# A change to a kernel

A Trainium2 kernel in raw Bass for eight cores. Each change is traced through the code before it is run; then its result is given, and at the end why.

## The inputs

From the reference program:

~~~python
kernel_name = 'mk_conv_seq_d4_conv_nchw192_r4_0d51c8'
~~~

The reference program's inputs, by name, type and shape, before any split over the cores:

~~~text
x: float32 [8, 48, 16, 16]
L0_conv_norm1_g: float32 [48]
L0_conv_norm1_b: float32 [48]
L0_conv_qkv_w: float32 [144, 48]
L0_conv_qkv_b: float32 [144]
L0_conv_proj_w: float32 [48, 48]
L0_conv_proj_b: float32 [48]
L0_conv_rpb_table: float32 [225, 6]
L0_conv_temperature: float32 [6, 1, 1]
L0_conv_norm2_g: float32 [48]
L0_conv_norm2_b: float32 [48]
L0_conv_fc1_w: float32 [192, 48]
L0_conv_fc1_b: float32 [192]
L0_conv_fc2_w: float32 [48, 192]
L0_conv_fc2_b: float32 [48]
L1_conv_gamma: float32 [48]
L1_conv_beta: float32 [48]
L1_conv_w_qkv: float32 [144, 48]
L1_conv_w_dw: float32 [144, 1, 3, 3]
L1_conv_b_dw: float32 [144]
L1_conv_w_proj: float32 [48, 48]
L1_conv_temperature: float32 [8, 1, 1]
L2_conv_x_proj_weight: float32 [4, 38, 48]
L2_conv_dt_projs_weight: float32 [4, 48, 6]
L2_conv_dt_projs_bias: float32 [4, 48]
L2_conv_A_logs: float32 [192, 16]
L2_conv_Ds: float32 [192]
L2_conv_ln_g: float32 [1, 48, 1, 1]
L2_conv_ln_b: float32 [1, 48, 1, 1]
L3_conv_norm1_g: float32 [48]
L3_conv_norm1_b: float32 [48]
L3_conv_w_sed: float32 [16, 48, 48]
L3_conv_proj_w: float32 [48, 48]
L3_conv_proj_b: float32 [48]
L3_conv_norm2_g: float32 [48]
L3_conv_norm2_b: float32 [48]
L3_conv_fc1_w: float32 [48, 192]
L3_conv_fc1_b: float32 [192]
L3_conv_fc2_w: float32 [192, 48]
L3_conv_fc2_b: float32 [48]
~~~

## The kernel

This version passes the check below. Parts that the changes do not touch are left out, as marked.

~~~python
from contextlib import ExitStack
import numpy as np
import concourse.bass as bass
import concourse.mybir as mybir
F32 = mybir.dt.float32
F32R = mybir.dt.float32r
BF16 = mybir.dt.bfloat16
I32 = mybir.dt.int32
ALU = mybir.AluOpType
ACT = mybir.ActivationFunctionType
AX = mybir.AxisListType
CORES = 8
C = 48
SIDE = 16
TOK = SIDE * SIDE
HT = TOK // 2
HB = 64
R = HB + C
ONE = C
EPS = 1e-5
WS = 8
WT = WS * WS
# ... lines 23 to 25 left out
AVW = 2 * D0 + 2
TOPK_DROP = 100.0
HID = 4 * C
HM = 64
# ... lines 30 to 33 left out
PROWS = SIDE + 2
QKV = 3 * C
TAP_PARTS = [((dy, 0), (dy, 2)) for dy in range(3)] + [((0, 1), (1, 1)), ((2, 1), None)]
TAP_AT = [(0, dy) for dy in range(3)] + [(1, 0), (1, 2)]
NTP = len(TAP_PARTS)
QPLACE = (slice(0, 3), slice(3, 6, 2), slice(4, 5))
KPLACE = (slice(2, 5), slice(0, 6, 5), slice(1, 2))
NPLACE = 6 * D1
SIDE_AT = H1 * HB
SHIFT = KPLACE[0].start * D1
NST, RDT, KDIR = 16, 6, 4
DB = 8
EB = C // DB
CB = 2
NCB = EB // CB
NCHUNK = KDIR * NCB
POS = 16
NWIN = TOK // POS
JP = POS // 2
POOL_JP = 3
DVE_JP = JP - POOL_JP
SIGNED_ORDER = (0, 5, 1, 2, 6, 3, 4, 7)
def column_map(parts):
    at, out = 0, {}
    for name, n in parts:
        out[name] = (at, n)
        at += n
    return out, at
GROUPS = {
# ... lines 63 to 74 left out
ROWS = {g: RDT + 1 if g == "step" else 128 for g in GROUPS}
MAPS = {g: column_map(parts) for g, parts in GROUPS.items()}
PLACE = {name: (g, *MAPS[g][0][name]) for g, parts in GROUPS.items() for name, _ in parts}
GAMMAS = ("a_g1", "a_g2", "b_g", "c_g", "d_g1", "d_g2")
def build(nc, drams, out):
    ctx = ExitStack()
    with ctx:
        def sb(name, shape, dt=F32):
            return ctx.enter_context(nc.sbuf_tensor(name, shape, dt))
        def sem(name):
            return ctx.enter_context(nc.semaphore(name))
# ... lines 86 to 88 left out
        def w(name, rows=slice(0, R), part=0, n=None):
            g, at, size = PLACE[name]
            n = size if n is None else n
            return tiles[g][rows, at + part * n:at + (part + 1) * n]
        ident = w("ident", all_rows)
# ... lines 94 to 174 left out
        NB = 4
# ... lines 176 to 186 left out
        bank = [ctx.enter_context(nc.psum_tensor(f"bank{i}", [128, 512], F32)) for i in range(8)]
        S = {name: sem(name) for name in (
# ... lines 189 to 194 left out
            "spread_act spread_dve v1_copied s1_mm s1_max mx_hi mx_mid less_mm less_copied s2_mm exp1 av1_mm v1_zeroed v1_ones "
            "av1_copied sums_mm rden1_set normed1 proj1_mm l1_out wd_mm wd_set z_mm xdup_mm xdup_set bc_mm bc_copied z_abs z_relu "
            "z_exp z_kept z_lost z_log z_sum ln_one_set delta_set du_set late_lost late_sum delta_late du_late dl_up dl_done dl_rep "
            "du_rep decay_set drive_set state_set weighed_set last_weighed y_mm img3_dve img3_act img3_pool signed_dve signed_pool "
            "sed_mm sed_gelu proj3_mm fc1b_mm gelu3 fc2b_mm out_set "
        ).split()}
        N = {n: sem(f"norm_{n}") for n in "cent sq var root root2 unit step scaled out".split()}
        class Norm:
            def __init__(self, number, cent, var, width=HT):
                self.at, self.cent, self.var = number + 1, bank[cent][0:R, 0:width], bank[var][0:R, 0:width]
                self.n = slice(0, width)
                self.gamma = halved[:, number:number + 1]
                self.centred = (S["y_mm"], NCHUNK) if number == 3 else (N["cent"], number + (number < 3))
        Y, DL_BANK, DU_BANK = 1, (6, 2, 3), (7, 0)
        NDL = len(DL_BANK)
        norm0, norm0b, norm1 = Norm(0, 0, 1), Norm(1, 0, 1), Norm(2, 0, 1)
        norm2, norm3, norm3b = Norm(3, Y, 0), Norm(4, 2, 3), Norm(5, 6, 7)
        def norm_variance(pe, n):
            pe.wait_ge(N["sq"], n.at)
            pe.matmul(n.var, w("avg"), sq[:, n.n], start=True, stop=True).then_inc(N["var"], 1)
        def norm_scalar(act, n, squares=True):
            if squares:
                act.wait_ge(*n.centred)
                act.activation(sq[:, n.n], n.cent, ACT.Square).then_inc(N["sq"], 1)
            act.wait_ge(N["var"], n.at)
            act.activation(root[:, n.n], n.var, ACT.Abs_reciprocal_sqrt, bias=w("eps")).then_inc(N["root"], 1)
            act.wait_ge(N["root"], n.at)
            act.activation(root2[:, n.n], root[:, n.n], ACT.Square).then_inc(N["root2"], 1)
        def norm_squares(dve, n):
            dve.wait_ge(*n.centred)
            dve.tensor_copy(cent_sb[:, n.n], n.cent).then_inc(S["cent_copied"], 1)
            dve.wait_ge(S["cent_copied"], 1)
            dve.tensor_tensor(sq[:, n.n], n.cent, cent_sb[:, n.n], ALU.mult).then_inc(N["sq"], 1)
        def norm_vector(dve, n):
            dve.wait_ge(N["root"], n.at)
            dve.tensor_tensor(unit[:, n.n], n.cent, root[:, n.n], ALU.mult).then_inc(N["unit"], 1)
            dve.wait_ge(N["root2"], n.at)
            dve.scalar_tensor_tensor(out=step[:, n.n], in0=n.var, scalar=EPS, in1=root2[:, n.n],
                                     op0=ALU.add, op1=ALU.mult).then_inc(N["step"], 1)
            dve.wait_ge(N["unit"], n.at)
            dve.wait_ge(N["step"], n.at)
            dve.scalar_tensor_tensor(out=scaled[:, n.n], in0=step[:, n.n], scalar=-3.0, in1=unit[:, n.n],
                                     op0=ALU.add, op1=ALU.mult).then_inc(N["scaled"], 1)
            dve.wait_ge(N["scaled"], n.at)
        def norm_out(dve, n, dst, beta):
            norm_vector(dve, n)
            dve.tensor_scalar(dst, scaled[:, n.n], n.gamma, w(beta), ALU.mult, ALU.add).then_inc(N["out"], 1)
        KEYS_FIRST = (1, 0)
        def own_cols(t):
            return slice(t * HT, (t + 1) * HT)
        def heads(ap):
            return ap.rearrange("p (h m) -> p h m", h=H0)
        def by_window(ap):
            return ap.rearrange("p (j r c) -> p r j c", j=2, r=WS)
        def by_row(ap):
            return ap.rearrange("p (r j c) -> p r j c", j=2, r=WS)
        def transposed(ap):
            return ap.rearrange("p (h w) -> p w h", h=SIDE)
        def tap_view(part, m):
            copy, dy = TAP_AT[part]
            at = dy * SIDE + m * HT
            return xp[tap_rows(part), copy, at:at + HT]
        def tap_rows(part):
            return slice(0, R) if TAP_PARTS[part][1] else slice(0, C)
        def place_image(half, copy, upper):
            dy, dx = ((1, 1), (1, -1)) [upper] if copy == 0 else ((1, 0), (0, 0))[upper]
            at = (half * WS + dy) * SIDE
            dst = xp[half_rows[upper], copy, at:at + HT].rearrange("p (r w) -> p r w", w=SIDE)
            src = scaled[half_rows[half], 0:HT].rearrange("p (r w) -> p r w", w=SIDE)
            return dst[:, :, max(dx, 0):SIDE + min(dx, 0)], src[:, :, max(-dx, 0):SIDE - max(dx, 0)]
        def skewed(m):
            at = m * 2 * SIDE_AT
            return wide[:, at:at + 2 * (SIDE_AT + SHIFT)].rearrange("p (s x) -> p s x", s=2)[:, :, 0:SIDE_AT] \
                .rearrange("p s (h x) -> p s h x", h=H1)[:, :, :, QPLACE[0].start * D1:QPLACE[0].stop * D1]
        def placed(m, side, place):
            at = (2 * m + side) * SIDE_AT
            return wide[:, at:at + SIDE_AT].rearrange("p (h x) -> p h x", h=H1)[:, :, 0:NPLACE].rearrange("p h (n d) -> p h n d", d=D1)[:, :, place, :]
        def pair_block(m, side, hp):
            at = (2 * m + side) * SIDE_AT + hp * 128
            return wide[:, at:at + 128]
        def q_at(h):
            return qk_st[h % 2 * HB:(h % 2 + 1) * HB, h // 2, 0, :]
        def q_less_at(h):
            return q_less[h % 2 * HB:(h % 2 + 1) * HB, h // 2, :]
        def k_at(h):
            return qk_st[h % 2 * HB:(h % 2 + 1) * HB, h // 2, 1, :]
        def by_head(ap):
            return ap.rearrange("p (s h d) -> p s h d", s=2, h=H1)
        S2_BANK = (1, 2, 3)
        AV1, LESS = 4, 0
        def v1_cells(m, ones):
            first, width, n = ((0, HB + D1, D1), (C, HB + 1, 1))[ones]
            return v1[:, m, first:first + H1 * width].rearrange("p (h x) -> p h x", x=width)[:, :, 0:n]
        def chunk(n):
            return n // NCB, n % NCB
        NSHARED = 2
        def decay_at(n):
            return bank[DL_BANK[n % NDL]]
        def reset_column(n):
            return TOK - (n // NCB >= 2)
        def weigh_states(engine, n, part=slice(0, CB)):
            return engine.tensor_tensor(weighed[:, n % NB, part, :], state[:, n % NB, part, :],
                                        rep[:, n // NCB, 1, :].unsqueeze(1).to_broadcast([128, part.stop - part.start, TOK]), ALU.mult)
        def of_parity(src, z, by_column):
            return src.rearrange("p (w h) -> p h w", w=SIDE)[:, :, z::2] if by_column else src[:, z::2]
        MIX_DVE, MIX_ACT, MIX_POOL = ((0, 0), (1, 0)), ((0, 1),), ((1, 1),)
        def place_mix(z, upper):
            dst = xn3[half_rows[upper], :, :].rearrange("p (a b z) n -> p z b a n", a=4, b=2)[:, 1 - z if upper else z]
            return dst, scaled[half_rows[z], 0:HT].rearrange("p (b a n) -> p b a n", b=2, a=4)
        def slots(jp, k3):
            j = 2 * jp
            half = (k3 ^ (j >> 3)) * (POS // 2)
            v = signed[:, jp, half:half + POS // 2, :].rearrange("p (a b z) n -> p a b (z n)", a=2, b=2)
            return v[:, ::-1 if j >> 2 & 1 else 1, ::-1 if j >> 1 & 1 else 1, :]
        def numbers(side):
            return wide[:, 0:4 * SIDE_AT].rearrange("p (m s h x) -> p m s h x", m=2, s=2, h=H1)[:, :, side, :, NPLACE:NPLACE + 2]
        FILLS = (
# ... lines 312 to 314 left out
        NZERO = len(FILLS)
        IMG_DVE = ((0, 0, 0), (1, 0, 0), (0, 0, 1), (1, 0, 1))
        IMG_ACT = ((0, 1, 0), (1, 1, 0))
        IMG_POOL = ((0, 1, 1), (1, 1, 1))
        block = ctx.enter_context(nc.Block())
        @block.sync
        def _(sync):
            for g in ("first", "qk", "window", "conv", "step", "scan", "mix"):
                sync.dma_start(tiles[g][:, :], drams[g]).then_inc(S[f"{g}_in"], 16)
            sync.wait_ge(S["out_set"], 1)
            sync.dma_start(out, o_sb[:, :]).then_inc(S["out_stored"], 16)
            sync.wait_ge(S["out_stored"], 16)
        @block.tensor
        def _(pe):
            def keep_clock(products, free):
                for _ in range(products):
                    pe.matmul(bank[free][:, :], idle[:, :], idle[:, :].unsqueeze(1).to_broadcast([128, 4, 128]), start=True, stop=True)
# ... lines 332 to 338 left out
            def shift(beta):
                return w(beta).to_broadcast([R, HT])
# ... lines 341 to 367 left out
            for biased in range(2):
# ... lines 369 to 372 left out
                for t in range(2):
                    o = bank[5 + t if not biased else (2, 4)[t]]
                    if biased:
                        pe.matmul(o[:, 0:S0W], ident, w("a_rpb", all_rows), start=True, stop=False)
# ... lines 377 to 383 left out
            pe.matmul(bank[1][0:R, R:2 * R], w("d_wpT"), w("centre"), start=True, stop=True).then_inc(S["fold_mm"], 1)
            for m in range(HB3):
                mm = pe.matmul(bank[3][:, m * R:(m + 1) * R], w("a_w2T", part=m, n=128), w("centre"), start=True, stop=True)
            mm.then_inc(S["fold_mm"], 1)
            for t in range(2):
                keep_clock((14, 2)[t], 0)
                if t:
                    pe.wait_ge(S["folded"], 3)
                pe.wait_ge(S["prob_exp"], t + 1)
                for hp in range(HP0):
                    mm = pe.transpose(bank[(7, 0)[t]][:, hp * 128:(hp + 1) * 128], prob0[:, t, hp * 128:(hp + 1) * 128], ident)
                mm.then_inc(S["prob_T"], 1)
            for t in range(2):
                keep_clock(1, 3)
                pe.wait_ge(S["prob_Tc"], t + 1)
                for u in range(2):
                    for hp in range(HP0):
                        mm = pe.matmul(bank[(1, 3)[t]][u * WT:(u + 1) * WT, hp * AVW:(hp + 1) * AVW],
                                       probT0[:, t, hp * 128 + u * WT:hp * 128 + (u + 1) * WT], vj[:, u, t, hp, :], start=True, stop=True)
                mm.then_inc(S["av_mm"], 1)
            pe.wait_ge(S["xnb_set"], 1)
            pe.matmul(norm0b.cent, w("centre"), xnb[:, :], start=True, stop=False)
            keep_clock(2, 7)
            pe.wait_ge(S["av_normed"], 2)
            pe.transpose(bank[5][0:R, 0:HT], on0[:, :], ident).then_inc(S["o_T"], 1)
            keep_clock(2, 7)
            pe.wait_ge(S["o_copied"], 1)
            pe.matmul(norm0b.cent, a_wp_c[:, :], ao0[:, :], start=False, stop=True).then_inc(N["cent"], 1)
            pe.matmul(bank[6][0:R, 0:HT], w("a_wp"), ao0[:, :], start=True, stop=True).then_inc(S["proj_mm"], 1)
            keep_clock(1, 7)
            norm_variance(pe, norm0b)
            for m in range(HB3):
                pe.matmul(bank[2][:, m * HT:(m + 1) * HT], w("a_w1", part=m, n=128), shift("a_b2"), start=m == 0, stop=False)
            keep_clock(2, 7)
            pe.wait_ge(S["a_w1_set"], 1)
            pe.wait_ge(N["scaled"], 2)
            for m in range(HB3):
                mm = pe.matmul(bank[2][:, m * HT:(m + 1) * HT], a_w1_g[:, m * 128:(m + 1) * 128], scaled[:, 0:HT], start=False, stop=m == HB3 - 1)
            mm.then_inc(S["fc1_mm"], 1)
            pe.wait_ge(S["x2b_set"], 1)
            pe.matmul(norm1.cent, w("centre"), by_window(x2b[:, :]), start=True, stop=False)
            keep_clock(2, 7)
            pe.wait_ge(S["gelu_set"], 1)
            for m in range(HB3):
                mm = pe.matmul(norm1.cent, a_w2_c[:, m * R:(m + 1) * R], by_window(hid[:, m * HT:(m + 1) * HT]), start=False, stop=m == HB3 - 1)
            mm.then_inc(N["cent"], 1)
            for m in range(HB3):
                mm = pe.matmul(bank[5][0:R, 0:HT], w("a_w2", all_rows, m, R), by_window(hid[:, m * HT:(m + 1) * HT]), start=m == 0, stop=m == HB3 - 1)
            mm.then_inc(S["fc2_mm"], 1)
            norm_variance(pe, norm1)
            keep_clock(9, 7)
            pe.wait_ge(S["wc_set"], 1)
            pe.wait_ge(S["bias_t_set"], 1)
            for m in range(2):
                pe.matmul(bank[2 + m][:, 0:QKV], one_row[:, :], bias_t[:, :], start=True, stop=False)
            keep_clock(2, 6)
            pe.wait_ge(S["img_dve"], len(IMG_DVE))
            pe.wait_ge(S["img_act"], len(IMG_ACT))
            pe.wait_ge(S["img_pool"], len(IMG_POOL))
            for m in range(2):
                for part in range(NTP):
                    mm = pe.matmul(bank[2 + m][:, 0:QKV], tap_view(part, m), wc[tap_rows(part), part, :], start=False, stop=part == NTP - 1)
                mm.then_inc(S["conv_mm"], 1)
            keep_clock(3, 0)
            pe.wait_ge(S["ident_b_set"], 1)
            for m in range(2):
                pe.wait_ge(S["k_ones"], 1)
                pe.wait_ge(S["split3"], m + 1)
                for hp in range(HP1):
                    for side in range(2):
                        at = (side * 2 + m) * 64
                        mm = pe.transpose(bank[4 + hp][:, at:at + 64].bitcast(BF16), pair_block(m, side, hp), ident_b[:, :])
                    if m:
                        mm.then_inc(S["spread_mm"], 1)
            for h in range(H1):
                if h == 0:
                    pe.wait_ge(S["spread_dve"], 1)
                elif h == 2:
                    pe.wait_ge(S["v1_copied"], 2)
                    pe.wait_ge(S["spread_act"], 1)
                elif h >= 4:
                    pe.wait_ge(S["spread_act"], max(h // 2, h - 4))
                for n in range(2):
                    mm = pe.matmul(bank[h][:, n * TOK:(n + 1) * TOK], q_at(h)[:, n * 128:(n + 1) * 128], k_at(h), start=True, stop=True)
                mm.then_inc(S["s1_mm"], 1)
            def weigh(h):
                pe.wait_ge(S["exp1"], h + 1)
                if h == 0:
                    pe.wait_ge(S["v1_ones"], 2)
                    pe.wait_ge(S["s1_max"], AV1 + 1)
                for m in range(2):
                    for n in range(2):
                        mm = pe.matmul(bank[AV1][n * HB:(n + 1) * HB, 0:HT], v1[:, m, h * HB:(h + 1) * HB], prob1[:, h % 3, m, n * HT:(n + 1) * HT],
                                       start=h == 0 and m == 0, stop=h == H1 - 1 and m == 1)
                mm.then_inc(S["av1_mm"], 1)
            def less_maximum(g):
                pe.wait_ge(S["mx_mid"], g + 1)
                if g:
                    pe.wait_ge(S["less_copied"], g)
                for m in range(2):
                    at = (2 * g + m) * 64
                    mm = pe.transpose(bank[LESS][:, at:at + 64].bitcast(BF16), pair_block(m, 0, g), ident_b[:, :])
                mm.then_inc(S["less_mm"], 1)
            for h in range(H1):
                if h % HG1 == 0:
                    g = h // HG1
                    if h == 0:
                        less_maximum(0)
                        keep_clock(2, S2_BANK[0])
                    pe.wait_ge(S["less_copied"], g + 1)
                if h < 3:
                    pe.wait_ge(S["s1_max"], S2_BANK[h] + 1)
                else:
                    pe.wait_ge(S["exp1"], h - 2)
                for m in range(2):
                    mm = pe.matmul(bank[S2_BANK[h % 3]][:, m * TOK:(m + 1) * TOK], k_at(h)[:, m * 128:(m + 1) * 128], q_less_at(h), start=True, stop=True)
                mm.then_inc(S["s2_mm"], 1)
                if h == 1:
                    less_maximum(1)
                    keep_clock(2, S2_BANK[2])
                elif h in (3, 5):
                    less_maximum(h // HG1 + 1)
                if 2 <= h < H1 - HG1:
                    weigh(h - 2)
            for h in range(H1 - HG1 - 2, H1):
                weigh(h)
            pe.wait_ge(S["s1_max"], H1)
            keep_clock(2, 6)
            pe.wait_ge(S["av1_copied"], 1)
            pe.matmul(bank[5][0:R, 0:HT], w("headrep", all_rows), av1[:, :], start=True, stop=True).then_inc(S["sums_mm"], 1)
            keep_clock(4, 6)
            pe.wait_ge(S["normed1"], 1)
            pe.matmul(bank[7][0:R, 0:HT], w("b_wp"), on1[:, :], start=True, stop=True).then_inc(S["proj1_mm"], 1)
            def step_sizes(pair):
                for half in range(2):
                    mm = pe.matmul(bank[pair][0:R, half * HT:(half + 1) * HT], wdt[:, half, pair, 0:R], xb[:, :], start=True, stop=True)
                mm.then_inc(S["z_mm"], 1)
            def replicate_bc(d):
                for which in range(2):
                    for half in range(2):
                        at = which * TOK + half * HT
                        mm = pe.matmul(bank[2 + d][:, at:at + HT], wrep[:, (2 * half + which) * KDIR + d, :, :].rearrange("p a n -> p (a n)"),
                                       xb[:, :], start=True, stop=True)
                mm.then_inc(S["bc_mm"], 1)
            keep_clock(3, 6)
            pe.wait_ge(S["l1_out"], 1)
            step_sizes(0)
            for half in range(2):
                mm = pe.matmul(bank[7][0:R, half * HT:(half + 1) * HT], w("doubler", part=half, n=R), xb[:, :], start=True, stop=True)
            mm.then_inc(S["xdup_mm"], 1)
            pe.wait_ge(S["wrep_set"], 1)
            step_sizes(1)
            for d in range(KDIR):
                replicate_bc(d)
            def replicate(n):
                d, q = chunk(n)
                for which in range(2):
                    if q == 0:
                        pe.wait_ge(S["dl_done"], 2 * d + which + 1)
                    if which:
                        if n >= 2:
                            pe.wait_ge(S["drive_set"], n - 1)
                        else:
                            pe.wait_ge(S[("xdup_set", "z_relu")[n]], 1)
                    elif n >= NDL:
                        pe.wait_ge(S["state_set"], n - NDL + 1)
                    elif n:
                        pe.wait_ge(S["bc_copied"], n)
                    to = bank[DU_BANK[n % 2]] if which else decay_at(n)
                    for i in range(CB):
                        e = q * CB + i
                        mm = pe.matmul(to[:, i * TOK:(i + 1) * TOK], selr[:, e * 128:(e + 1) * 128],
                                       (dl_hl, du_hl)[which][:, d, :], start=True, stop=True)
                    if not which:
                        at = reset_column(n)
                        mm = pe.matmul(to[:, at:at + 1], idle[:, :], idle[:, 0:1], start=True, stop=True)
                    mm.then_inc(S[("dl_rep", "du_rep")[which]], 1)
            def sum_states(n):
                d, q = chunk(n)
                pe.wait_ge(S["weighed_set"], n + 1)
                for i in range(CB):
                    if i and n >= NCHUNK - NSHARED:
                        pe.wait_ge(S["last_weighed"], n - (NCHUNK - NSHARED) + 1)
                    for z in range(2):
                        mm = pe.matmul(bank[Y][z * HB:(z + 1) * HB, 0:HT], w("selc", all_rows, q * CB + i, HB), of_parity(weighed[:, n % NB, i, :], z, d % 2),
                                       start=False, stop=n == NCHUNK - 1 and i == CB - 1)
                mm.then_inc(S["y_mm"], 1)
            pe.wait_ge(S["selr_set"], 1)
            replicate(0)
            replicate(1)
            pe.wait_ge(S["z_relu"], 2)
            pe.wait_ge(S["skip_set"], 1)
            keep_clock(2, Y)
            for z in range(2):
                for half in range(2):
                    own = slice(half * HT // 2, (half + 1) * HT // 2)
                    pe.matmul(bank[Y][z * HB:(z + 1) * HB, own], skip[:, half * HB:(half + 1) * HB], xb[:, z::2], start=half == 0, stop=False)
            for n in range(NCHUNK):
                if n + 2 < NCHUNK:
                    replicate(n + 2)
                if n >= 2:
                    sum_states(n - 2)
            sum_states(NCHUNK - 2)
            sum_states(NCHUNK - 1)
            keep_clock(1, 2)
            norm_variance(pe, norm2)
            pe.matmul(norm3.cent, w("centre"), shift("c_b"), start=True, stop=False)
            keep_clock(7, 4)
            pe.wait_ge(S["centre_set"], 1)
            pe.wait_ge(N["scaled"], 4)
            for b in range(2):
                mm = pe.matmul(bank[2][0:R, b * HT // 2:(b + 1) * HT // 2], centre_g[:, :],
                               scaled[:, 0:HT].rearrange("p (i a j b) -> p b a i j", i=4, a=4, j=4)[:, b], start=False, stop=b == 1)
            mm.then_inc(N["cent"], 1)
            keep_clock(1, 4)
            norm_variance(pe, norm3)
            keep_clock(4, 4)
            pe.wait_ge(N["out"], 2)
            for to, half_weights in ((bank[5], lambda z: ident[0:R, z * HB:(z + 1) * HB]), (bank[6], lambda z: w("centre2", part=z, n=HB))):
                for high in range(2):
                    for z in range(2):
                        for b in range(2):
                            pe.matmul(to[high * HB:(high + 1) * HB, 0:HT].rearrange("p (a b z n) -> p b z a n", a=2, b=2, z=2)[:, b, z], half_weights(z),
                                      xc[:, :].rearrange("p (i h a j b) -> p h b a i j", i=4, h=2, a=2, j=4)[:, high, b], start=z == 0 and b == 0, stop=False)
            keep_clock(4, 7)
            pe.wait_ge(S["mix_in"], 16)
            for jp in SIGNED_ORDER:
                if jp < DVE_JP:
                    pe.wait_ge(S["signed_dve"], jp + 1)
                else:
                    pe.wait_ge(S["signed_pool"], jp - DVE_JP + 1)
                for k3 in range(2):
                    mm = pe.matmul(bank[4][k3 * HB:(k3 + 1) * HB, 0:HT], w("wsed", part=jp, n=HB), slots(jp, k3), start=jp == SIGNED_ORDER[0], stop=jp == SIGNED_ORDER[-1])
            mm.then_inc(S["sed_mm"], 1)
            keep_clock(1, 2)
            pe.wait_ge(S["sed_gelu"], 1)
            pe.matmul(norm3b.cent, d_wp_c[:, :], z3[:, :], start=False, stop=True).then_inc(N["cent"], 1)
            pe.matmul(bank[5][0:R, 0:HT], w("d_wp"), z3[:, :], start=False, stop=True).then_inc(S["proj3_mm"], 1)
            keep_clock(1, 2)
            norm_variance(pe, norm3b)
            for m in range(HB3):
                pe.matmul(bank[0][:, m * HT:(m + 1) * HT], w("d_w1", part=m, n=128), shift("d_b2"), start=m == 0, stop=False)
            keep_clock(2, 2)
            pe.wait_ge(S["d_w1_set"], 1)
            pe.wait_ge(N["scaled"], 6)
            for m in range(HB3):
                mm = pe.matmul(bank[0][:, m * HT:(m + 1) * HT], d_w1_g[:, m * 128:(m + 1) * 128], scaled[:, 0:HT], start=False, stop=m == HB3 - 1)
            mm.then_inc(S["fc1b_mm"], 1)
            keep_clock(3, 2)
            pe.wait_ge(S["gelu3"], 1)
            for m in range(HB3):
                mm = pe.matmul(bank[1][0:R, 0:HT], w("d_w2", all_rows, m, R), hid3[:, m * HT:(m + 1) * HT], start=m == 0, stop=m == HB3 - 1)
            mm.then_inc(S["fc2b_mm"], 1)
        @block.scalar
        def _(act):
            act.preload_act_table(ACT.Abs_reciprocal_sqrt)
            act.wait_ge(S["first_in"], 16)
            norm_scalar(act, norm0)
            for i, t in enumerate(KEYS_FIRST):
                act.wait_ge(S["qk_mm"], i + 1)
                act.activation(qk_sq[:, own_cols(t)], bank[2 + 4 * t][0:R, 0:HT], ACT.Square).then_inc(S["qk_squared"], 1)
            for i, t in enumerate(KEYS_FIRST):
                act.wait_ge(S["len_floor"], i + 1)
                act.activation(qk_root[:, own_cols(t)], qk_len[:, own_cols(t)], ACT.Abs_reciprocal_sqrt).then_inc(S["len_root"], 1)
                act.wait_ge(S["len_root"], i + 1)
                act.activation(qk_root2[:, own_cols(t)], qk_root[:, own_cols(t)], ACT.Square).then_inc(S["len_root2"], 1)
            act.wait_ge(S["tmask_set"], 1)
            act.wait_ge(S["qk_normed"], 1)
            for h in (4, 5):
                a = act.activation(kx[:, h, :], qk_n[:, HT:TOK], ACT.Copy, scale=tmask[:, h:h + 1])
            a.then_inc(S["kx_odd"], 1)
            act.wait_ge(S["v_mm"], 1)
            act.wait_ge(S["zeroed"], 3)
            act.activation(vj[:, :, :, :, :].rearrange("p u t h d -> p (u t h) d")[:, :, 0:2 * D0],
                           bank[4][:, 0:4 * C].rearrange("p (g d) -> p g d", d=2 * D0), ACT.Copy).then_inc(S["v_copied"], 1)
            act.preload_act_table_set("natural_log_exp_and_others")
            act.wait_ge(S["wd_mm"], 1)
            act.activation(wdt[:, :, :, :].rearrange("p a b n -> p (a b n)"), bank[0][0:R, :], ACT.Copy).then_inc(S["wd_set"], 1)
            act.wait_ge(S["window_in"], 16)
            act.activation(ident_b[:, :], ident, ACT.Copy).then_inc(S["ident_b_set"], 1)
            act.wait_ge(S["scan_in"], 16)
            act.activation(a_col[:, :], w("c_alog", all_rows), ACT.Exp).then_inc(S["a_exp"], 1)
            act.wait_ge(S["zeroed"], NZERO)
            act.activation(ln_one[:, :], on1[0:R, 0:1], ACT.Ln, bias=1.0).then_inc(S["ln_one_set"], 1)
            act.wait_ge(S["fold_mm"], 1)
            act.activation(a_wp_c[:, :], bank[1][0:R, 0:R], ACT.Copy).then_inc(S["folded"], 1)
            act.activation(d_wp_c[:, :], bank[1][0:R, R:2 * R], ACT.Copy).then_inc(S["folded"], 1)
            act.wait_ge(S["fold_mm"], 2)
            act.activation(a_w2_c[:, :], bank[3][:, 0:HB3 * R], ACT.Copy).then_inc(S["folded"], 1)
            for t in range(2):
                act.wait_ge(S["row_max"], t + 1)
                if t == 0:
                    for h in range(H0):
                        a = act.activation(prob0[:, t, h * WT:(h + 1) * WT], logit[:, t, h, :], ACT.Exp, bias=nmx0[:, t, h:h + 1])
                    a.then_inc(S["prob_exp"], 1)
                else:
                    act.wait_ge(S["logit_less"], 1)
                    act.activation(prob0[:, t, :], logit[:, t, :, :].rearrange("p h m -> p (h m)"), ACT.Exp).then_inc(S["prob_exp"], 1)
            for t in range(2):
                act.wait_ge(S["prob_T"], t + 1)
                act.activation(probT0[:, t, :], bank[(7, 0)[t]][:, 0:S0W], ACT.Copy).then_inc(S["prob_Tc"], 1)
            act.preload_act_table(ACT.Abs_reciprocal_sqrt)
            act.wait_ge(S["o_T"], 1)
            act.activation(ao0[:, :], bank[5][0:R, 0:HT], ACT.Copy).then_inc(S["o_copied"], 1)
            norm_scalar(act, norm0b)
            act.preload_act_table(ACT.Gelu)
            act.wait_ge(S["fc1_mm"], 1)
            act.activation(hid[:, :], bank[2][:, 0:HB3 * HT], ACT.Gelu).then_inc(S["gelu_set"], 1)
            act.preload_act_table(ACT.Abs_reciprocal_sqrt)
            norm_scalar(act, norm1)
            act.wait_ge(S["conv_in"], 16)
            act.wait_ge(N["scaled"], 3)
            for half, copy, upper in IMG_ACT:
                dst, src = place_image(half, copy, upper)
                act.activation(dst, src, ACT.Identity, scale=halved[half_rows[half], 2:3], bias=w("b_b", half_rows[half])).then_inc(S["img_act"], 1)
            act.preload_act_table_set("natural_log_exp_and_others")
            for m in range(2):
                act.wait_ge(S["conv_mm"], m + 1)
                act.activation(skewed(m).rearrange("p s h (n d) -> p s h n d", d=D1),
                               by_head(bank[2 + m][:, 0:2 * C]).unsqueeze(3).to_broadcast([128, 2, H1, 3, D1]), ACT.Copy).then_inc(S["split1"], 1)
                act.wait_ge(S["res1"], m + 1)
                act.activation(placed(m, 0, QPLACE[1]), by_head(cres[:, m, :])[:, 0].unsqueeze(2).to_broadcast([128, H1, 2, D1]), ACT.Copy).then_inc(S["split2_q"], 1)
            act.wait_ge(S["v1_zeroed"], 1)
            for m in range(2):
                act.activation(v1_cells(m, 0), bank[2 + m][:, 2 * C:QKV].rearrange("p (h d) -> p h d", d=D1), ACT.Copy).then_inc(S["v1_copied"], 1)
            for hp in range(1, HP1):
                act.wait_ge(S["spread_mm"], hp + 1)
                act.activation(qk_st[:, hp, :, :].rearrange("p s n -> p (s n)"), bank[4 + hp][:, 0:TOK].bitcast(BF16), ACT.Copy).then_inc(S["spread_act"], 1)
            def copy_less(g):
                act.wait_ge(S["less_mm"], g + 1)
                act.activation(q_less[:, g, :], bank[LESS][:, g * 128:(g + 1) * 128].bitcast(BF16), ACT.Copy).then_inc(S["less_copied"], 1)
            copy_less(0)
            for h in range(H1):
                act.wait_ge(S["s2_mm"], h + 1)
                if h >= 3:
                    act.wait_ge(S["av1_mm"], h - 2)
                act.activation(prob1[:, h % 3, :, :].rearrange("p m n -> p (m n)"), bank[S2_BANK[h % 3]][:, :], ACT.Exp).then_inc(S["exp1"], 1)
                if h in (0, 2, 4):
                    copy_less(h // 2 + 1)
            act.wait_ge(S["av1_mm"], H1)
            act.activation(av1[:, :], bank[AV1][:, 0:HT], ACT.Copy).then_inc(S["av1_copied"], 1)
            def soft_exp(p):
                act.wait_ge(S["z_mm"], p + 1)
                act.activation(zabs[:, p, :], bank[p][0:R, 0:TOK], ACT.Abs).then_inc(S["z_abs"], 1)
                act.wait_ge(S["z_abs"], p + 1)
                act.activation(zexp[:, p, :], zabs[:, p, :], ACT.Exp, scale=-1.0).then_inc(S["z_exp"], 1)
            def soft_log(p):
                act.wait_ge(S["z_exp"], p + 1)
                act.activation(zlog[:, p, :], zexp[:, p, :], ACT.Ln, bias=1.0).then_inc(S["z_log"], 1)
            def copy_bc(d):
                act.wait_ge(S["bc_mm"], d + 1)
                src, dst = bank[2 + d][:, :], rep[:, d, :, :].rearrange("p a n -> p (a n)")
                if d % 2:
                    src = src.rearrange("p (a h w) -> p a w h", a=2, h=SIDE)
                    dst = dst.rearrange("p (a w h) -> p a w h", a=2, h=SIDE)
                act.activation(dst, src, ACT.Copy).then_inc(S["bc_copied"], 1)
            def upper_bits(d):
                for which in range(2):
                    act.wait_ge(S[("delta_set", "du_set")[which] if d < 2 else ("delta_late", "du_late")[which]], 1)
                    rows = half_rows[d % 2]
                    src, dst = (delta, du)[which][rows, d // 2, :], (dl_hl, du_hl)[which][rows, d, :]
                    if d % 2:
                        src, dst = transposed(src), dst.rearrange("p (w h) -> p w h", w=SIDE)
                    act.activation(dst, src, ACT.Copy).then_inc(S["dl_up"], 1)
            def decays(n):
                d, q = chunk(n)
                act.wait_ge(S["dl_rep"], n + 1)
                at = reset_column(n)
                for i, part in enumerate((slice(0, at), slice(at + 1, CB * TOK))):
                    e = d * EB + q * CB + i
                    a = act.activation(decay_at(n)[:, part], decay_at(n)[:, part], ACT.Exp, scale=a_col[:, e:e + 1])
                a.then_inc(S["decay_set"], 1)
            soft_exp(0)
            act.wait_ge(S["xdup_mm"], 1)
            act.activation(x_dup[:, :], bank[7][0:R, 0:TOK], ACT.Copy).then_inc(S["xdup_set"], 1)
            soft_log(0)
            soft_exp(1)
            copy_bc(0)
            soft_log(1)
            upper_bits(0)
            upper_bits(1)
            act.wait_ge(S["a_neg"], 1)
            for n in range(NCHUNK):
                decays(n)
                if n < KDIR - 1:
                    copy_bc(n + 1)
                if n in (3, 4):
                    upper_bits(n - 1)
            act.preload_act_table(ACT.Abs_reciprocal_sqrt)
            norm_scalar(act, norm2)
            norm_scalar(act, norm3)
            act.wait_ge(S["mix_in"], 16)
            act.wait_ge(N["scaled"], 5)
            act.wait_ge(S["zeroed"], NZERO)
            for z, upper in MIX_ACT:
                dst, src = place_mix(z, upper)
                act.activation(dst, src, ACT.Identity, scale=halved[half_rows[z], 4:5], bias=w("d_b1", half_rows[z])).then_inc(S["img3_act"], 1)
            act.preload_act_table(ACT.Gelu)
            act.wait_ge(S["sed_mm"], 1)
            act.activation(z3[:, :], bank[4][0:R, 0:HT], ACT.Gelu).then_inc(S["sed_gelu"], 1)
            act.preload_act_table(ACT.Abs_reciprocal_sqrt)
# ... lines 785 to 789 left out
        def _(dve):
# ... lines 791 to 833 left out
            def next_largest(t, first, last):
                dve.wait_ge(S["top_cut"], t + 1)
                for h in range(first, last):
                    op = dve.max(top_b[:, t, h, :], dropped[:, t, h, :])
                if last == H0:
                    op.then_inc(S["top_b8"], 1)
            def among_largest(t):
                dve.wait_ge(S["top_b8"], t + 1)
                dve.tensor_tensor(keep[:, t, :, :], sc[t], top_b[:, t, :, 7:8].to_broadcast([128, H0, WT]), ALU.is_ge).then_inc(S["keep_set"], 1)
            def put_kept(t):
                dve.wait_ge(S["keep_set"], t + 1)
                dve.wait_ge(S["dropped_set"], t + 1)
                dve.wait_ge(S["biased_mm"], t + 1)
                dve.copy_predicated(logit[:, t, :, :], keep[:, t, :, :].bitcast(I32), heads(bank[(2, 4)[t]][:, 0:S0W])).then_inc(S["logit_set"], 1)
            def row_maxima(t):
                dve.wait_ge(S["logit_set"], t + 1)
                dve.tensor_reduce(nmx0[:, t, :], logit[:, t, :, :], AX.X, ALU.max, negate=True).then_inc(S["row_max"], 1)
# ... lines 851 to 926 left out
            def soft_max(p):
                dve.wait_ge(S["z_abs"], p + 1)
                dve.tensor_scalar(zrelu[:, p, :], bank[p][0:R, 0:TOK], 0.0, ln_one[:, 0:1], ALU.max, ALU.subtract).then_inc(S["z_relu"], 1)
            def soft_kept(p):
                dve.wait_ge(S["z_exp"], p + 1)
                dve.tensor_scalar(kept1[:, p, :], zexp[:, p, :], 1.0, -1.0, ALU.add, ALU.add).then_inc(S["z_kept"], 1)
# ... lines 933 to 948 left out
            def lower_bits(d):
                for which in range(2):
                    dve.wait_ge(S["dl_up"], 2 * d + which + 1)
                    rows, other = half_rows[d % 2], half_rows[1 - d % 2]
                    src, split = (delta, du)[which][rows, d // 2, :], (dl_hl, du_hl)[which]
                    up, low = split[rows, d, :].bitcast(F32), split[other, d, :]
                    if d % 2:
                        src = transposed(src)
                        up, low = (ap.rearrange("p (w h) -> p w h", w=SIDE) for ap in (up, low))
                    dve.tensor_tensor(low, src, up, ALU.subtract).then_inc(S["dl_done"], 1)
            def drive_in(n):
                d, q = chunk(n)
                if q == 0:
                    dve.wait_ge(S["bc_copied"], d + 1)
                dve.wait_ge(S["du_rep"], n + 1)
                if n >= NB:
                    dve.wait_ge(S["state_set"], n - NB + 1)
                dve.tensor_tensor(drive[:, n % NB, :, :], bank[DU_BANK[n % 2]][:, :].rearrange("p (i n) -> p i n", i=CB),
                                  rep[:, d, 0, :].unsqueeze(1).to_broadcast([128, CB, TOK]), ALU.mult).then_inc(S["drive_set"], 1)
            def scan(n):
                d, q = chunk(n)
                way = -1 if d >= 2 else 1
                dve.wait_ge(S["decay_set"], n + 1)
                dve.wait_ge(S["drive_set"], n + 1)
                if n >= NB:
                    dve.wait_ge(S["weighed_set"], n - NB + 1)
                flat = [t[:, n % NB, :, :].rearrange("p i n -> p (i n)")[:, ::way] for t in (state, drive)]
                dve.tensor_tensor_scan(flat[0], decay_at(n)[:, 0:CB * TOK][:, ::way], flat[1], 0.0, ALU.mult, ALU.add).then_inc(S["state_set"], 1)
# ... lines 977 to 1013 left out
        def _(pool):
# ... lines 1015 to 1062 left out
            for n in range(NCHUNK):
                pool.wait_ge(S["state_set"], n + 1)
                if n % NCB == 0:
                    pool.wait_ge(S["bc_copied"], n // NCB + 1)
                if n >= NB:
                    pool.wait_ge(S["y_mm"], n - NB + 1)
                weigh_states(pool, n, slice(0, CB if n < NCHUNK - NSHARED else 1)).then_inc(S["weighed_set"], 1)
            pool.wait_ge(S["weighed_set"], NCHUNK)
            pool.wait_ge(S["mix_in"], 16)
# ... lines 1072 to 1084 left out
    def conj(v):
        if len(v) == 1:
            return v
        h = len(v) // 2
        return np.concatenate([conj(v[:h]), -v[h:]])
    def mult(a, b):
        if len(a) == 1:
            return a * b
        h = len(a) // 2
        a1, a2, b1, b2 = a[:h], a[h:], b[:h], b[h:]
        return np.concatenate([mult(a1, b1) - mult(conj(b2), a2), mult(b2, a1) + mult(a2, conj(b1))])
# ... lines 1096 to 1099 left out
    def put(name):
        g, at, n = PLACE[name]
        return arrays[g][:, at:at + n]
    def column(name, value, n=1):
        for half in range(2):
            put(name)[half * HB:half * HB + C] = np.reshape(value, (C, n))
    def matrix(name, value):
        for half in range(2):
            lo = half * HB
            put(name)[lo:lo + C, lo:lo + C] = value
    def mlp(tag, w1, b1, w2, b2):
        for m in range(HB3):
            units = slice(m * HM, (m + 1) * HM)
            for half in range(2):
                lo = half * HB
                here = slice(m * 128 + half * HM, m * 128 + (half + 1) * HM)
                put(f"{tag}_w1")[lo:lo + C, here] = w1[:, units]
                put(f"{tag}_w1")[ONE, here] = b1[units]
                put(f"{tag}_w2")[half * HM:(half + 1) * HM, m * R + lo:m * R + lo + C] = w2[units]
        column(f"{tag}_c2", b2)
# ... lines 1120 to 1211 left out
def kernel(**inputs):
# ... lines 1213 to 1217 left out
    drams = {g: nc.dram_tensor(f"w_{g}", u.shape, F32, kind="ExternalInput").ap() for g, u in shared.items()}
    out = nc.dram_tensor("out", (R, HT), F32, kind="ExternalOutput").ap()
# ... lines 1220 to 1222 left out
    for i in range(CORES):
        first = shared["first"].copy()
        x = v["x"][i].reshape(C, 2, WS, 2, WS).transpose(1, 0, 3, 2, 4).reshape(2, C, HT)
        for half in range(2):
            first[half * HB:half * HB + C, at:at + n] = x[half]
        in_maps.append({f"w_{g}": first if g == "first" else u for g, u in shared.items()})
    results = run_bass_kernel_spmd(nc, in_maps, core_ids=list(range(CORES))).results
    halves = np.stack([r["out"] for r in results])
# ... lines 1231 to 1233 left out
~~~

## The check

Each version is built for the chip and then run in the instruction-level simulator with its race detector on. The run must end, and the outputs must be finite and agree with the reference within bounds. A version can fail by a data race, a semaphore race, a deadlock, NaN or inf, wrong values, a read of memory that it has not written, or a refusal by the build. The simulator fills memory that was never written with NaN and refuses most reads of bytes that still belong to an earlier tile. The race detector takes semaphore waits and drains, with what follows from them, as order. Queue order serves between TensorE's matmuls and transposes, except in the row-tile case below; on another engine it does not order a compute instruction's write after an earlier compute instruction's read, whatever the distance. It also counts as data races, when nothing orders them, two engines on one PSUM bank and 32-partition quadrant, reads included; two matmuls from different row tiles of one tiling mode into one bank and quadrant; and two Pool instructions in which different Q7 cores both read or both write the same 16 partitions, the cores being counted from each operand's start partition. A wait on an engine's compute instruction covers its earlier compute instructions. Most reads of SBUF or PSUM bytes last written under another tensor's name are refused, padding included.

## Change 1, to the kernel above

~~~diff
--- before.py
+++ after.py
@@ -581,6 +581,9 @@
             for n in range(NCHUNK):
                 if n + 2 < NCHUNK:
                     replicate(n + 2)
+                    if n == 0:
+                        pe.wait_ge(S["bc_copied"], 3)
+                    keep_clock(4 if n < 3 else 1, 4)
                 if n >= 2:
                     sum_states(n - 2)
             sum_states(NCHUNK - 2)
~~~

### Trace

1. The diff has one hunk, in the PE's chunk loop. After `replicate(n + 2)`, trip n = 0 gains `pe.wait_ge(S["bc_copied"], 3)`. Trips 0 to 9 gain `keep_clock(4 if n < 3 else 1, 4)`, which writes all of PSUM bank 4 and reads `idle`. No new semaphore, buffer or tensor appears.

2. Constants: EB = 48/8 = 6, CB = 2, NCB = 3, NCHUNK = 4·3 = 12. `n + 2 < NCHUNK` holds for n = 0..9. The products number 4 on each of trips 0, 1 and 2, and 1 on each of trips 3 to 9, so 19 matmuls. Each is `pe.matmul(bank[free][:, :], idle[:, :], idle[:, :].unsqueeze(1).to_broadcast([128, 4, 128]), start=True, stop=True)`: K = 128, 512 fp32 columns, one 2 KiB bank. This form is legal for TensorE, and the printed code already issues it as `keep_clock(7, 4)` on this very bank.

3. Does anyone still need bank 4 when trip 0 writes it? `replicate_bc(d)` writes `bank[2 + d]`, so d = 2 leaves B and C of direction 2 in bank 4. The reader is `copy_bc(2)` on ACT, `src = bank[2 + d][:, :]`, which increments `bc_copied`. Without a wait this would be both a race and lost data.

4. What does the value 3 mean? Only `copy_bc` increments `bc_copied`, by 1 each, on the ACT queue. ACT issues `copy_bc(0)` before its chunk loop, then `if n < KDIR - 1: copy_bc(n + 1)`: d = 1 after `decays(0)`, d = 2 after `decays(1)`, d = 3 after `decays(2)`. The Trainium skill describes ScalarE's queue as strict FIFO, and a wait on an engine's compute instruction covers its earlier compute instructions. The third increment is `copy_bc(2)`, the bank 4 reader, so trip 0's writes follow the read. Trips 1 to 9 follow in PE order.

5. Can the new wait deadlock? At trip 0 the PE has issued replicate(0), (1), (2). To reach count 3 ACT needs `dl_rep` >= 1 for `decays(0)`, `bc_mm` >= 2, `dl_rep` >= 2 for `decays(1)`, and `bc_mm` >= 3. All four `replicate_bc` calls and both dl_rep increments precede the wait in PE order. `decays(1)` waits on neither scan nor drive.

6. Is there a hidden cycle through DVE? Before `decays(0)` ACT waits for `a_neg`, whose increment is not printed. `replicate(2)` already waits `bc_copied` >= 2 (`elif n:` with n = 2), which is reached only after `decays(0)`, hence after `a_neg`. That wait and `drive_set` >= 1 both stand before the new one. From count 2 to count 3 only `decays(1)` and `copy_bc(2)` remain, and their inputs are already issued. No cycle arises.

7. Do other accesses of bank 4 fall inside the loop? `decay_at` uses banks 6, 2, 3; `DU_BANK` uses 7 and 0; `Y` is 1; `copy_bc(3)` reads bank 5. `drive_in` and `weigh_states` read `rep` in SBUF, not the bank. The earlier AV1 use of bank 4, read by ACT into `av1`, precedes the `replicate_bc(2)` write through `av1_copied`. Some DVE lines are left out; among the printed lines no DVE or Pool access touches bank 4 here.

8. Does `start=True` disturb an open accumulation? The open group is Y in bank 1, run with `start=False` through `sum_states`. The Trainium skill puts the region cleared by `first_mm` at the one bank holding the output, across the written quadrants. Bank 4 holds no open group, so the Y sums keep their bits.

9. What of row tiles and bank conflicts? The new matmuls use all 128 rows and only the PE writes bank 4. `decays` on ACT and `drive_in` and `scan` on DVE run concurrently in banks 6, 2, 3, 7, 0. None of them shares a bank with the new matmuls.

10. Who consumes what is left in bank 4? `keep_clock(7, 4)` overwrites it, and the signed products open with `start=jp == SIGNED_ORDER[0]` before `sed_gelu` reads rows 0:R. Those follow in PE order with a fresh start, so the filler never reaches a result. `idle` feeds the reset column of `replicate(0)` already, so its bytes were set before this point.

11. Weighing: the riskiest access is the first filler write over bank 4 while direction 2's B and C may sit uncopied there. `pe.wait_ge(S["bc_copied"], 3)` closes it, and step 5 shows that count can be reached. Left-out DVE lines are the remaining uncertainty. The forecast is that the check is passed.

Verdict before the run: it passes the check (chance of passing: 93 in 100).

### Result

The version passed the check. It also gave the right result on a Trainium2 chip.

## Why change 1 passed

A near version failed with a data race:

~~~text
PsumBankConflict: PSUM bank conflict (core 0): PE WRITE(bank4) and the earlier Activation READ(bank4) both use PSUM bank 4, partitions 0-31, and nothing orders them: the earlier instruction is Activation instruction #78 and engine PE is only synchronized with Activation instructions through #75.
Prior Instruction I-849 : ACT Activation wait:S[bc_mm]>=3 out=[dt.float32@rep_set+1024:[[2048, 128], [1, 512]]] in=[dt.float32@bank4_set:[[512, 128], [1, 512]], 0, 1, 0] func=ActivationFunctionType.Copy  update:S[bc_copied]++1
[cut]
~~~

From that version to this one:

~~~diff
--- before.py
+++ after.py
@@ -582,4 +582,6 @@
                 if n + 2 < NCHUNK:
                     replicate(n + 2)
+                    if n == 0:
+                        pe.wait_ge(S["bc_copied"], 3)
                     keep_clock(4 if n < 3 else 1, 4)
                 if n >= 2:
~~~

The easiest break is trip n = 0: `keep_clock(4 if n < 3 else 1, 4)` writes all of bank 4, where `replicate_bc(2)` left its products through `bank[2 + d]`. ACT must still read them in `copy_bc(2)`.

The near version had the filler without the added wait. Before the filler, the only wait on ACT in `replicate(2)` is for `bc_copied` >= 2 through `elif n:`, which covers `copy_bc(1)`; its other wait, `drive_set` >= 1, is on DVE. After that, ACT issues two activations in `decays(1)` and then `copy_bc(2)`. That fits the message: PE is synchronised through #75, and the unordered read of bank 4 is #78, with `wait:S[bc_mm]>=3` and destination `rep_set+1024`, which is direction 2.

`pe.wait_ge(S["bc_copied"], 3)` raises the covered count to that read, so all 19 filler products follow it. The count is reachable: `copy_bc(2)` needs only `bc_mm` >= 3 and `decays(1)` needs `dl_rep` >= 2, both issued on PE earlier.

The deciding rule comes from the check and the message: two engines on one PSUM bank and quadrant need an order, reads included. The Trainium skill's PSUM page states the same hazard for the chip. Later, `start=jp == SIGNED_ORDER[0]` overwrites the filler before the Gelu reads bank 4.

The trace in hindsight. The forecast was right. Step 4 decided it: the third `bc_copied` increment is `copy_bc(2)`, the bank 4 reader, and the near version's message names that read. Step 5's reachability also holds. Steps 4, 6 and 7 rested partly on left-out lines: that only `copy_bc` increments `bc_copied`, where `a_neg` is raised, and that no unprinted DVE or Pool line touches bank 4 in the loop. The simulator's pass settles these for the check, and the chip's right result bears out the values.

To carry over. When filler matmuls are added on a PSUM bank, find the last read of that bank by another engine, and count whether PE's latest wait covers that very read or only an earlier one on the same semaphore. Then check that the needed count can be reached from work already issued.
